# A change to a kernel

A Trainium2 kernel in Tile for eight cores. Each change is traced through the code before it is run; then its result is given, and at the end why.

## The inputs

From the reference program:

~~~python
kernel_name = 'mk_cond_seq_d1_seqx_r2_beb6f3'
def setup_float32(seed: int=0):
    np.random.seed(seed)
    _w = jnp.asarray
    def _rec_inputs():
        import jax
        import jax.numpy as jnp
        _rk = jax.random.key(0)
        x = 1.648e-05 + 1 * jax.random.normal(jax.random.fold_in(_rk, 1), (2, 2048, 576), jnp.float32)
        _lenS = 2048 - jax.random.randint(jax.random.fold_in(_rk, 7), (2,), 0, max(1, 2048 // 4) + 1, jnp.int32)
        _lenS2 = 2048 - jax.random.randint(jax.random.fold_in(_rk, 8), (2,), 0, max(1, 2048 // 4) + 1, jnp.int32)
        cond_1152 = 0.00914911 + 1.00357 * jax.random.normal(jax.random.fold_in(_rk, 11), (2, 576), jnp.float32)
        return (x, cond_1152)
    x, cond_1152 = _rec_inputs()
    def _L0_cond_setup():
        import jax, jax.numpy as jnp
        import numpy as np
        HID = 576
        HEADS = 16
        HD = HID // HEADS
        MLP = int(HID * 4.0)
        def _ln(x, eps, gamma=None, beta=None):
            mu = jnp.mean(x, axis=-1, keepdims=True)
            var = jnp.mean(jnp.square(x - mu), axis=-1, keepdims=True)
            y = (x - mu) / jnp.sqrt(var + eps)
            if gamma is not None:
                y = y * gamma + beta
            return y
        key = jax.random.key(0)
        ks = jax.random.split(key, 12)
        B, N, C = (8, 512, HID)
        s = lambda k, *sh: jax.random.normal(k, sh, dtype=jnp.float32) * 0.02
        return {'x': jax.random.normal(ks[0], (B, N, C), dtype=jnp.float32), 'c': jax.random.normal(ks[1], (B, C), dtype=jnp.float32), 'w_qkv': s(ks[2], C, 3 * C), 'b_qkv': jnp.zeros((3 * C,), jnp.float32), 'w_proj': s(ks[3], C, C), 'b_proj': jnp.zeros((C,), jnp.float32), 'qn_g': jnp.ones((HD,), jnp.float32), 'qn_b': jnp.zeros((HD,), jnp.float32), 'kn_g': jnp.ones((HD,), jnp.float32), 'kn_b': jnp.zeros((HD,), jnp.float32), 'w1': s(ks[4], C, MLP), 'b1': jnp.zeros((MLP,), jnp.float32), 'w2': s(ks[5], MLP, C), 'b2': jnp.zeros((C,), jnp.float32), 'w_ada': s(ks[6], C, 6 * C), 'b_ada': jnp.zeros((6 * C,), jnp.float32)}
    _L0_cond_all = _L0_cond_setup()
    _L0_cond_in = {k: v for k, v in _L0_cond_all.items() if k in ('w_qkv', 'b_qkv', 'w_proj', 'b_proj', 'qn_g', 'qn_b', 'kn_g', 'kn_b', 'w1', 'b1', 'w2', 'b2', 'w_ada', 'b_ada')}
    del _L0_cond_all
    return {'x': x, 'cond_1152': cond_1152, 'L0_cond_w_qkv': _L0_cond_in['w_qkv'], 'L0_cond_b_qkv': _L0_cond_in['b_qkv'], 'L0_cond_w_proj': _L0_cond_in['w_proj'], 'L0_cond_b_proj': _L0_cond_in['b_proj'], 'L0_cond_qn_g': _L0_cond_in['qn_g'], 'L0_cond_qn_b': _L0_cond_in['qn_b'], 'L0_cond_kn_g': _L0_cond_in['kn_g'], 'L0_cond_kn_b': _L0_cond_in['kn_b'], 'L0_cond_w1': _L0_cond_in['w1'], 'L0_cond_b1': _L0_cond_in['b1'], 'L0_cond_w2': _L0_cond_in['w2'], 'L0_cond_b2': _L0_cond_in['b2'], 'L0_cond_w_ada': _L0_cond_in['w_ada'], 'L0_cond_b_ada': _L0_cond_in['b_ada']}
def setup_inputs():
    return {k: jnp.asarray(v).astype(jnp.bfloat16) for k, v in setup_float32(0).items()}
~~~

## The kernel

This version passes the check below. Parts that the changes do not touch are left out, as marked.

~~~python
import numpy as np
import ml_dtypes
import concourse.bass as bass
import concourse.tile as tile
from concourse import mybir
BF = mybir.dt.bfloat16
F32 = mybir.dt.float32
ALU = mybir.AluOpType
ACTF = mybir.ActivationFunctionType
AX = mybir.AxisListType
ET = mybir.EngineType
PSUM = bass.MemoryType.PSUM
GROUPS = [list(range(8))]
C = 576
NT = 16
NCH = 4
CH = 512
NH = 18
SLACK = 400
DBG = print
def input_shard_spec():
    cores = ("core_a", "core_b", "hbm")
    return {
        "x": (None, cores, None),
        "L0_cond_w_ada": (None, cores),
        "L0_cond_b_ada": (cores,),
    }
def kernel(tc, ins, outs):
# ... lines 29 to 33 left out
    qn_g, qn_b, kn_g = ins["L0_cond_qn_g"], ins["L0_cond_qn_b"], ins["L0_cond_kn_g"]
    w1, b1 = ins["L0_cond_w1"], ins["L0_cond_b1"]
    w2, b2 = ins["L0_cond_w2"], ins["L0_cond_b2"]
    w_ada, b_ada = ins["L0_cond_w_ada"], ins["L0_cond_b_ada"]
# ... lines 38 to 48 left out
    d_own = nc.inline_tensor(own_np.astype(bf), name="c_own")
    with (
        tc.tile_pool(name="const", bufs=1) as cst,
        tc.tile_pool(name="bigp", bufs=2) as bigp,
        tc.tile_pool(name="work", bufs=2) as wk,
        tc.tile_pool(name="small", bufs=4) as sm,
        tc.tile_pool(name="pp", bufs=6) as pp,
        tc.tile_pool(name="post", bufs=1) as po,
        tc.tile_pool(name="ps_s", bufs=2, space=PSUM) as ps_s,
        tc.tile_pool(name="ps_o", bufs=1, space=PSUM) as ps_o,
        tc.tile_pool(name="ps_a", bufs=1, space=PSUM) as ps_a,
        tc.tile_pool(name="ps_m", bufs=1, space=PSUM) as ps_m,
    ):
        mbank = ps_m.tile([128, 512], F32, name="mbank")
        mturn = [0]
        def mtile(shape, dt=F32):
            mturn[0] ^= 1
            ap = mbank[0:shape[0], 256 * mturn[0]:256 * mturn[0] + 256]
            if dt != F32:
                ap = ap.bitcast(dt)
            n = int(np.prod(shape[1:]))
            ap = ap[:, 0:n]
            return ap.rearrange("p (a b) -> p a b", b=shape[2]) if len(shape) == 3 else ap
        def atile(shape, dt=F32):
            return ps_a.tile(shape, dt, name="acc", tag="acc")
        def otile(i, shape=(128, CH), dt=F32):
            return ps_o.tile(list(shape), dt, name=f"o{i}", tag=f"o{i}")
        def stile(shape=(128, 2, CH), dt=F32):
            return ps_s.tile(list(shape), dt, name="s", tag="s")
        epsc = cst.tile([128, 4], F32, name="epsc")
# ... lines 79 to 83 left out
        crow = cst.tile([2, 640], BF, name="crow")
        nc.vector.memset(crow[:, 576:640], 0.0)
        nc.scalar.dma_start(out=crow[:, 0:576], in_=cond[:, :])
        cmat = cst.tile([128, 384], BF, name="cmat")
        nc.sync.dma_start(out=cmat[:], in_=d_cm[:, :])
        ident, dsel, bsel = cmat[:, 0:128], cmat[:, 128:256], cmat[0:2, 256:384]
        xown = cst.tile([128, NCH, C], BF, name="xown")
        def load_x(g):
            for b in range(2):
                nc.sync.dma_start(out=xown[64 * b:64 * b + 64, 2 * g:2 * g + 2, :],
                                  in_=x[b, 128 * g:128 * g + 128, :].rearrange("(c t) n -> t c n", t=64))
        load_x(0)
        wada = cst.tile([128, 5, 432], BF, name="wada")
        nc.scalar.dma_start(out=wada[:, 0:4, :], in_=w_ada[0:512, :].rearrange("(k p) n -> p k n", p=128))
        nc.scalar.dma_start(out=wada[0:64, 4, :], in_=w_ada[512:576, :])
        nc.scalar.dma_start(out=wada[64:65, 4, :], in_=b_ada[:].unsqueeze(0))
        pid = nc.sync.partition_id()
        hg = pid // 2
        wq = cst.tile([128, 5, 432], BF, name="wq")
        gsl = bass.ds(hg, 1)
        wqs = w_qkv[0:512, :].rearrange("(k p) (j g n) -> p k g j n", p=128, j=3, g=4)
        for j in range(3):
            nc.sync.dma_start(out=wq[:, 0:4, j * 144:(j + 1) * 144],
                              in_=wqs[:, :, gsl, j, :].rearrange("p k o n -> p k (o n)"))
        nc.sync.dma_start(out=wq[0:64, 4, :].rearrange("p (j n) -> p j n", j=3),
                          in_=w_qkv[512:576, :].rearrange("p (j g n) -> p g j n", j=3, g=4)[:, gsl].rearrange("p o j n -> p (o j) n"))
        nc.sync.dma_start(out=wq[64:65, 4, :].rearrange("p (j n) -> p j n", j=3),
                          in_=b_qkv.rearrange("(j g n) -> g j n", j=3, g=4)[gsl])
        own = cst.tile([2, 1], BF, name="own")
        nc.sync.dma_start(out=own[:], in_=d_own[bass.ds(pid, 1), :, :].rearrange("o a b -> (o a) b"))
        load_x(1)
        gv = cst.tile([1, 3, 128], BF, name="gv")
        nc.gpsimd.memset(gv[:, 0, :], 1.0)
        nc.gpsimd.memset(gv[:, 1, :], 6.0)
        nc.gpsimd.memset(gv[:, 2, :], 0.0)
        for i, v in enumerate((qn_g, kn_g, qn_b)):
            nc.scalar.dma_start(out=gv[:, i, :].rearrange("p (a d) -> p a d", a=2)[:, :, 0:36],
                                in_=v[:].unsqueeze(0).partition_broadcast(2).rearrange("a o d -> o a d"))
        wproj = cst.tile([128, 8, C], BF, name="wproj")
        wps = w_proj.rearrange("(t a d) n -> a d t n", a=2, d=36)
        bpb = cst.tile([128, 2, C], BF, name="bpb")
        w1t = cst.tile([128, 5, 2304], BF, name="w1t")
        w2t = cst.tile([128, NH, C], BF, name="w2t")
        def late_loads():
            last = xT[NCH - 1]
            for w in (bpb, w1t, w2t):
                nc.vector.tensor_copy(out=w[0:1, 0, 0:1], in_=last[0:1, 0, 0, 0:1])
            nc.vector.tensor_copy(out=bpb[0:1, 1, 0:1], in_=last[0:1, 0, 0, 0:1])
            nc.vector.tensor_copy(out=w1t[0:65, 4, 0:1], in_=last[0:65, 0, 0, 0:1])
            for r in (32, 96):
                nc.vector.tensor_copy(out=wproj[r:r + 4, 0, 0:1], in_=last[r:r + 4, 0, 0, 0:1])
                for q in range(2):
                    nc.vector.memset(wproj[r:r + 32, 4 * q:4 * q + 4, :], 0.0)
            nc.sync.dma_start(out=bpb[:, 0, :], in_=b_proj[:].partition_broadcast(128))
            nc.sync.dma_start(out=bpb[:, 1, :], in_=b2[:].partition_broadcast(128))
            for a in range(2):
                nc.sync.dma_start(out=wproj[64 * a:64 * a + 36, :, :], in_=wps[a])
            nc.sync.dma_start(out=w1t[64:65, 4, :], in_=b1[:].unsqueeze(0))
            nc.sync.dma_start(out=w1t[0:64, 4, :], in_=w1[512:576, :])
            for k in range(4):
                nc.sync.dma_start(out=w1t[:, k, :], in_=w1[128 * k:128 * k + 128, :])
            for k in range(0, NH, 6):
                nc.sync.dma_start(out=w2t[:, k:k + 6, :], in_=w2[128 * k:128 * k + 768, :].rearrange("(k p) n -> p k n", p=128))
        halfc = cst.tile([1, 1], F32, name="halfc")
        nc.gpsimd.memset(halfc[:], 0.5)
        mhalf = cst.tile([128, 8], F32, name="mhalf")
        nc.gpsimd.memset(mhalf[:], -0.5)
        xh, knq = [], []
        for i in range(2):
            t = cst.tile([128, 640], BF, name=f"xh{i}")
# ... lines 154 to 156 left out
        def ln_stats(src, width):
            st = sm.tile([128, 2, 6], F32, name="st")
            h = width // 2
            for i in range(2):
                nc.vector.bn_stats(out=st[:, i, :], in_=src[:, i * h:(i + 1) * h])
            mv = sm.tile([128, 2], F32, name="mv")
            nc.vector.bn_aggr(out=mv[:], in_=st[:])
            return mv
        def spin(n):
            w = stile()
            for i in range(n):
                nc.tensor.matmul(w[:, i % 2, 0:384], lhsT=ident, rhs=cmat[:], start=True, stop=True)
        KT = cst.tile([128, 2, 2048], BF, name="KT")
        V = cst.tile([128, NT, 4, 64], BF, name="V")
        nc.gpsimd.memset(V[:, :, :, 37:64], 0.0)
        nc.gpsimd.memset(V[:, :, :, 36:37], 1.0)
        kq = cst.tile([128, 4, 8, 64], BF, name="kq")
        nc.gpsimd.memset(kq[:, :, :, 37:64], 0.0)
        nc.gpsimd.memset(kq[:, :, 4:8, 36:37], 1.0)
        mine = cst.tile([2, 432], BF, name="mine")
        every = cst.tile([2, 8, 432], BF, name="every")
        ev = every[:].rearrange("p r f -> p (r f)")
        xT = [cst.tile([128, 5, 8, 64], BF, name=f"xT{c}") for c in range(NCH)]
        lnr = {}
        def ln_a(c):
            mv = ln_stats(xown[:, c, :], C)
            rs = sm.tile([128, 2], F32, name="rs")
            nc.scalar.activation(rs[:, 0:1], mv[:, 1:2], ACTF.Ln, bias=epsc[:, 0:1])
            nc.scalar.activation(rs[:, 1:2], rs[:, 0:1], ACTF.Exp, scale=-0.5)
            lnr[c] = mv, rs
        def ln_b(c):
            mv, rs = lnr[c]
            nc.vector.tensor_scalar(xh[c % 2][:, 0:C], xown[:, c, :], mv[:, 0:1], rs[:, 1:2], ALU.subtract, ALU.mult)
        xsrc = {}
        def ln_tr(c):
            tp = otile(c % 2, (128, 5, 128), BF)
            for k in range(5):
                nc.tensor.transpose(tp[:, k, :], xh[c % 2][:, k * 128:(k + 1) * 128], ident)
            return tp
        def ln_ev(c, tp, n):
            xs = bigp.tile([128, 4, 2, 5, 64], BF, name="big", tag="big")
            for h in range(n):
                nc.scalar.copy(out=xs[:, h], in_=tp[:].rearrange("p k (b t) -> p b k t", b=2))
            xsrc[c] = xs
        def ln_rep(c, n):
            flat = xsrc[c][:].rearrange("p h b k t -> p h (b k t)")
            src = flat[:, 0:2, :] if n == 2 else flat[:, 0:1, :].to_broadcast([128, 3, 640])
            nc.vector.tensor_copy(out=flat[:, n:4, :], in_=src)
        def send_x(cc, c):
            cc.remote_dma_broadcast_einops(xT[c][:], xsrc[c][:].rearrange("p h b k t -> p (h b) k t"),
                                           remote_sem=cc.sems[c], rearrange="R p S k t -> S p k R t")
            cc.wait_inc(cc.sems[c], 16, acquire=[xT[c][:]])
        QTs = {}
        def new_qt(c):
            QTs[c] = po.tile([128, 2, CH], BF, name="QT", bufs=2)
        ws = cst.tile([128, 5, 432], BF, name="ws")
        def tok(t):
            return xT[t // 4][:].rearrange("p k r t -> p k (r t)")[:, :, (t % 4) * 128:(t % 4) * 128 + 128]
        def proj_part(m, t, lo, n, ks):
            xt = tok(t)
            for k in ks:
                r = 128 if k < 4 else 65
                nc.tensor.matmul(m, lhsT=xt[0:r, k, :], rhs=ws[0:r, k, lo:lo + n], start=k == 0, stop=k == 4)
        def tr(tp, slot, lo):
            for pr in range(2):
                nc.tensor.transpose(tp[:, pr, :], slot[:, lo + 2 * pr:lo + 2 * pr + 2, :].rearrange("p a b -> p (a b)"), ident)
        with (
            tc.manual_schedule(engines={ET.PE, ET.Activation, ET.DVE}),
            tc.collective(replica_groups=GROUPS, shared_outs=[every[:]] + [r[:] for r in xT], sems=5) as cc,
        ):
            ct_ps = mbank[:, 256:512].bitcast(BF)[:, 0:10].rearrange("p (a b) -> p a b", b=2)
            for k in range(5):
                nc.tensor.transpose(ct_ps[:, k, :], crow[:, k * 128:(k + 1) * 128], ident[0:2, 0:2])
            spin(6)
            cneg = cst.tile([128, 10], F32, name="cneg")
            ctf = ct_ps.rearrange("p a b -> p (a b)")
            ce = cst.tile([128, 10], F32, name="ce")
            nc.vector.tensor_scalar(cneg[:], ctf, -1.0, 80.0, ALU.mult, ALU.min)
            nc.scalar.activation(ce[:], cneg[:], ACTF.Exp)
            nc.scalar.activation(cneg[:], ce[:], ACTF.Ln, bias=epsc[:, 3:4])
            nc.scalar.activation(ce[:], cneg[:], ACTF.Exp, scale=-1.0)
            siluT = cst.tile([128, 5, 2], BF, name="siluT")
            nc.vector.tensor_tensor(siluT[:].rearrange("p a b -> p (a b)"), ctf, ce[:], ALU.mult)
            nc.vector.memset(siluT[64:65, 4, :], 1.0)
            mod_ps = atile([2, 432])
            for k in range(5):
                n = 128 if k < 4 else 65
                nc.tensor.matmul(mod_ps[:], lhsT=siluT[0:n, k, :], rhs=wada[0:n, k, :], start=k == 0, stop=k == 4)
            ln_a(0)
            ln_a(1)
            ln_b(0)
            ln_b(1)
            nc.vector.tensor_copy(out=mine[:], in_=mod_ps[:])
            cc.remote_dma_broadcast_einops(every[:], mine[:], remote_sem=cc.sems[4], repeat="R p f -> S p R f")
            cc.wait_inc(cc.sems[4], 16, acquire=[every[:]])
            tp0, tp1 = ln_tr(0), ln_tr(1)
            spin(6)
            ln_ev(0, tp0, 2)
            ln_ev(1, tp1, 2)
            wsum = cst.tile([128, 5, 8], F32, name="wsum")
            wv4 = wq[:, :, 0:288].rearrange("p k (h d) -> p k h d", d=36)
            for lo, hi, r in ((0, 2, 128), (2, 4, 128), (4, 5, 65)):
                nc.vector.tensor_reduce(wsum[0:r, lo:hi], wv4[0:r, lo:hi], axis=AX.X, op=ALU.add)
                nc.vector.tensor_scalar_mul(wsum[0:r, lo:hi], wsum[0:r, lo:hi], 1.0 / 36.0)
            for k in range(5):
                r = 128 if k < 4 else 65
                nc.gpsimd.tensor_tensor(wv4[0:r, k], wv4[0:r, k],
                                        wsum[0:r, k, :].unsqueeze(2).to_broadcast([r, 8, 36]), ALU.subtract)
            ln_rep(0, 2)
            send_x(cc, 0)
            mc_ps = mbank[:, 0:10]
            for j in (1, 0):
                for k in range(5):
                    n = 128 if k < 4 else 64
                    nc.tensor.matmul(mc_ps[0:n, j * 5 + k:j * 5 + k + 1], lhsT=ev[:, j * C + k * 128:j * C + k * 128 + n],
                                     rhs=own[:], start=True, stop=True)
            shT = cst.tile([128, 5], BF, name="shT")
            sc1 = cst.tile([128, 5], F32, name="sc1")
# ... lines 275 to 293 left out
            for u in range(2):
                sp = stile()
                for i in range(2):
                    proj_part(sp[:, i, 0:432], 2 * u + i, 0, 432, range(5))
                sps.append(sp)
            ln_a(2)
            ln_a(3)
            ln_b(2)
            ln_b(3)
            g_ps = mbank[:, 256:260]
            for i in range(3):
                nc.tensor.matmul(g_ps[:, i:i + 1], lhsT=gv[:, i, :], rhs=gv[:, 0, 40:41], start=True, stop=True)
            tp2, tp3 = ln_tr(2), ln_tr(3)
            gain = cst.tile([128, 4], F32, name="gain")
            gg = cst.tile([1, 2, 36], F32, name="gg")
            gst = cst.tile([1, 4], F32, name="gst")
            nc.vector.tensor_copy(out=gain[:, 2:4], in_=g_ps[:, 1:3])
            nc.vector.tensor_scalar(gain[:, 0:1], g_ps[:, 0:1], gain[:, 2:3], 1.0 / 6.0, ALU.mult, ALU.mult)
            nc.vector.tensor_scalar(gain[:, 1:2], gain[:, 3:4], gain[:, 2:3], 1.0 / 6.0, ALU.mult, ALU.mult)
            nc.gpsimd.tensor_tensor(gg[:, 0, :], gv[:, 0, 0:36], gv[:, 1, 0:36], ALU.mult)
            nc.gpsimd.tensor_tensor(gg[:, 1, :], gv[:, 2, 0:36], gv[:, 1, 0:36], ALU.mult)
            nc.gpsimd.tensor_tensor(gg[:, 1, :], gg[:, 1, :], gg[:, 1, :], ALU.mult)
            nc.vector.tensor_reduce(gst[:, 0:1], gg[:, 0, :], axis=AX.X, op=ALU.max, apply_absolute_value=True)
            nc.vector.tensor_reduce(gst[:, 1:2], gg[:, 1, :], axis=AX.X, op=ALU.add)
            nc.gpsimd.tensor_tensor(gst[:, 2:3], gst[:, 1:2], halfc[:], ALU.pow)
            gb16 = cst.tile([1, 128], BF, name="gb16")
            nc.vector.tensor_scalar(gst[:, 3:4], gst[:, 0:1], -6.0, gst[:, 2:3], ALU.mult, ALU.subtract)
            nc.vector.tensor_copy(out=gb16[:], in_=gst[:, 3:4].to_broadcast([1, 128]))
            mb_ps = mbank[:, 264:265]
            nc.tensor.matmul(mb_ps, lhsT=gb16[:], rhs=gv[:, 0, 40:41], start=True, stop=True)
            negm = cst.tile([128, 1], BF, name="negm")
            nc.vector.tensor_copy(out=negm[:], in_=mb_ps)
            nc.vector.tensor_copy(out=kq[:, :, 0:4, 36:37], in_=negm[:].unsqueeze(1).unsqueeze(1).to_broadcast([128, 4, 4, 1]))
            new_qt(0)
            ss, sq = [], []
            for u in range(2):
                sq.append(wk.tile([128, 2, 288], BF, name="hsq"))
                ss.append(sm.tile([128, 2, 16], F32, name="hss"))
                nc.scalar.activation(sq[u][:], sps[u][:, :, 0:288], ACTF.Square)
                nc.vector.tensor_reduce(ss[u][:, 0, :], sq[u][:].rearrange("p i (h d) -> p (i h) d", d=36), axis=AX.X, op=ALU.add)
            for u in range(2):
                nc.scalar.activation(ss[u][:, 1, :], ss[u][:, 0, :], ACTF.Ln, bias=epsc[:, 1:2], scale=1.0 / 36.0)
# ... lines 336 to 354 left out
            for c in (2, 3):
                ln_rep(c, 1)
                send_x(cc, c)
        def evac_k(t, tp):
            nc.vector.tensor_copy(out=KT[:, :, t * 128:(t + 1) * 128], in_=tp)
        def evac_q(t, tp):
            j = t % 4
            nc.vector.tensor_scalar(QTs[t // 4][:, :, j * 128:(j + 1) * 128], tp[:], gain[:, 0:1], gain[:, 1:2],
                                    ALU.mult, ALU.add)
        def norm_pool(sb, dst, n):
            sq = wk.tile([128, n, 36], BF, name="sq")
            nc.vector.tensor_tensor(sq[:], sb, sb, ALU.mult)
            ss = sm.tile([128, 2, n], F32, name="ss")
            nc.vector.tensor_reduce(ss[:, 0, :], sq[:], axis=AX.X, op=ALU.add)
            nc.vector.tensor_scalar(ss[:, 0, :], ss[:, 0, :], 1.0 / 36.0, 1e-5, ALU.mult, ALU.add)
            nc.gpsimd.tensor_tensor(ss[:, 1, :], ss[:, 0, :], mhalf[:, 0:n], ALU.pow)
            nc.gpsimd.tensor_tensor(dst[:, :, 0:36], sb, ss[:, 1, :].unsqueeze(2).to_broadcast([128, n, 36]), ALU.mult)
        def kv_chain(lo, hi):
            done = {}
            end = 0
            for t in range(lo, hi + 2):
                if t < hi:
                    m = atile([128, 288])
                    proj_part(m[:], t, 144, 288, range(0, 3))
                    yield 400, 0, None
                    proj_part(m[:], t, 144, 288, range(3, 5))
                    sb = wk.tile([128, 4, 36], BF, name="ksb")
                    nc.vector.tensor_copy(out=sb[:].rearrange("p a b -> p (a b)"), in_=m[:, 0:144])
                    nc.vector.tensor_copy(out=V[:, t, :, 0:36], in_=m[:, 144:288].rearrange("p (h d) -> p h d", d=36))
                    norm_pool(sb[:], kq[:, t % 4, 4:8], 4)
                    done[t] = yield 270, 0, None
                if t >= lo + 2:
                    u = t - 2
                    yield 0, done[u] + 4300, None
                    tp = mtile([128, 2, 128], BF)
                    tr(tp, kq[:, u % 4], 4)
                    evac_k(u, tp)
                    yield 130, (done[t] + 900 if t < hi else 0), ("kv", u)
                else:
                    yield 0, done[t] + 900, None
        def q_chain(lo, hi):
            done = {}
            for t in range(lo, hi + 2):
                if t < hi:
                    if t % 4 == 0:
                        new_qt(t // 4)
                    m = mtile([128, 144])
                    proj_part(m, t, 0, 144, range(5))
                    sb = wk.tile([128, 4, 36], BF, name="qsb")
                    nc.vector.tensor_copy(out=sb[:].rearrange("p a b -> p (a b)"), in_=m)
                    norm_pool(sb[:], kq[:, t % 4, 0:4], 4)
                    done[t] = yield 330, 0, None
                if t >= lo + 2:
                    u = t - 2
                    yield 0, done[u] + 4300, None
                    tp = mtile([128, 2, 128], BF)
                    tr(tp, kq[:, u % 4], 0)
                    evac_q(u, tp)
                    yield 130, 0, ("q", u)
        def att_s(c, pr, k):
            s = stile()
            qt = QTs[c]
            for h in range(2):
                for a in range(2):
                    nc.tensor.matmul(s[64 * h:64 * h + 64, a, :],
                                     lhsT=KT[64 * a:64 * a + 64, pr, k * 128 + 64 * h:k * 128 + 64 * h + 64],
                                     rhs=qt[64 * a:64 * a + 64, pr, :], start=True, stop=True)
            p = pp.tile([128, 2, CH], BF, name="p")
            nc.scalar.activation(p[:], s[:], ACTF.Exp)
            return p
        def att_pv(o, pr, k, p, first, last):
            for h in range(2):
                for a in range(2):
                    nc.tensor.matmul(o[h][64 * a:64 * a + 64, :], lhsT=V[64 * h:64 * h + 64, k, 2 * pr + a, :],
                                     rhs=p[64 * h:64 * h + 64, a, :], start=first, stop=last, skip_group_check=True)
        oacc = [po.tile([128, CH], F32, name=f"oacc{i}") for i in range(2)]
        def flush(o, pr, first, last):
            acc = oacc[pr]
            if first:
                nc.vector.tensor_copy(out=acc[:], in_=o[0][:])
            else:
                nc.vector.tensor_tensor(acc[:], acc[:], o[0][:], ALU.add)
            if not last:
                nc.vector.tensor_tensor(acc[:], acc[:], o[1][:], ALU.add)
                return None
            ob = po.tile([128, CH], BF, name="ob", bufs=2)
            nc.vector.tensor_tensor(ob[:], acc[:], o[1][:], ALU.add)
            return ob
        def now():
            return bg.pe
        def end_gen(ob, pr, asrc):
            den = mtile([128, 4, 2])
            for q in range(4):
                nc.tensor.matmul(den[:, q, :], lhsT=ob[:, 128 * q:128 * q + 128], rhs=dsel[:, 0:128:64], start=True, stop=True)
            rec = sm.tile([128, 4, 2], F32, name="rec")
            nc.vector.reciprocal(rec[:], den)
            rb = po.tile([128, 4, 2, 64], BF, name="rb", bufs=2)
            nc.gpsimd.tensor_copy(out=rb[:], in_=rec[:].unsqueeze(3).to_broadcast([128, 4, 2, 64]))
            yield 250, now() + 1800, None
            for h in range(2):
                bc = mtile([128, 256])
                for q in range(2):
                    nc.tensor.matmul(bc[:, 128 * q:128 * q + 128], lhsT=rb[:, 2 * h + q].rearrange("p a d -> p (a d)"),
                                     rhs=ident, start=True, stop=True)
                sl = slice(256 * h, 256 * h + 256)
                nc.vector.tensor_tensor(asrc[:, 4 * h:4 * h + 4, pr, :], ob[:, sl].rearrange("p (j t) -> p j t", t=64),
                                        bc.rearrange("p (j t) -> p j t", t=64), ALU.mult)
                yield 130, now() + 0, None
        G = {}
        def mod_gen():
            for name, idx, add1 in (("g1", 2, 0), ("sh2", 3, 0), ("sc2", 4, 1), ("g2", 5, 0)):
                g = cst.tile([128, C], BF, name=name)
                for h in range(2):
                    m = atile([128, 288])
                    nc.tensor.matmul(m[:], lhsT=bsel, rhs=ev[:, idx * C + h * 288:idx * C + (h + 1) * 288], start=True, stop=True)
                    if add1:
                        nc.vector.tensor_scalar_add(g[:, h * 288:(h + 1) * 288], m[:], 1.0)
                    else:
                        nc.vector.tensor_copy(out=g[:, h * 288:(h + 1) * 288], in_=m[:])
                    yield 150, now() + 900, None
                G[name] = g
            nc.gpsimd.tensor_tensor(bpb[:, 0, :], bpb[:, 0, :], G["g1"][:], ALU.mult)
            nc.gpsimd.tensor_tensor(bpb[:, 1, :], bpb[:, 1, :], G["g2"][:], ALU.mult)
            yield 0, now() + 0, None
        recvs = {}
        def a2a_gen(c, asrc):
            recv = po.tile([128, 2, 8, 64], BF, name="recv", bufs=2)
            with tc.collective(replica_groups=GROUPS, shared_outs=[recv[:]], sems=1) as cc:
                cc.remote_dma_broadcast_einops(recv[:], asrc[:], remote_sem=cc.sems[0], rearrange="R p S a t -> S p a R t")
                cc.wait_inc(cc.sems[0], 16, acquire=[recv[:]])
            recvs[c] = recv
            yield 0, 0, None
        def post(c, tail=False):
            recv = recvs[c]
            x1 = po.tile([128, C], F32, name="x1")
            nc.gpsimd.tensor_tensor(x1[:], xown[:, c, :], bpb[:, 0, :], ALU.add)
            for h in range(2):
# ... lines 492 to 500 left out
                y = wk.tile([128, 288], F32, name="y")
# ... lines 502 to 505 left out
            rs = sm.tile([128, 2], F32, name="rs2")
            nc.gpsimd.tensor_scalar_add(rs[:, 0:1], mv[:, 1:2], 1e-6)
            nc.gpsimd.tensor_tensor(rs[:, 1:2], rs[:, 0:1], mhalf[:, 0:1], ALU.pow)
            xn = wk.tile([128, C], BF, name="xn")
# ... lines 510 to 515 left out
            x2T = po.tile([128, 5, 128], BF, name="x2T")
# ... lines 517 to 522 left out
            def w1_mm(dst, g):
                for k in range(5):
                    r = 128 if k < 4 else 65
                    nc.tensor.matmul(dst, lhsT=w1t[0:r, k, g * 128:(g + 1) * 128], rhs=x2T[0:r, k, :],
                                     start=k == 0, stop=k == 4)
            hT = po.tile([128, NH, 128], BF, name="hT")
            if tail:
                for lo in range(0, NH, 8):
                    hi = min(lo + 8, NH)
                    sp = stile((128, 8, 128))
                    for g in range(lo, hi):
                        w1_mm(sp[:, g - lo, :], g)
                    nc.scalar.activation(hT[:, lo:hi, :], sp[:, 0:hi - lo, :], ACTF.Gelu)
                    yield 0, now() + 0, None
            else:
                hpre = po.tile([128, NH, 128], BF, name="hpre")
                for g in range(NH):
                    m = mtile([128, 128])
                    w1_mm(m, g)
                    nc.vector.tensor_copy(out=hpre[:, g, :], in_=m)
                    yield 310, 0, None
                yield 0, now() + 1800, None
                nc.scalar.activation(hT[:], hpre[:], ACTF.Gelu)
                bg.act_busy(4600)
                yield 0, now() + 3600, None
            ot = po.tile([128, C], BF, name="ot", bufs=2)
            gath = bigp.tile([128, 8, C], BF, name="big", tag="big")
            ov = out.rearrange("b (r c t) n -> b c t r n", r=8, c=NCH)
            for h in range(2):
                sl = slice(h * 288, (h + 1) * 288)
                m = otile(h, (128, 288)) if tail else atile([128, 288])
                for k in range(NH):
                    nc.tensor.matmul(m[:], lhsT=hT[:, k, :], rhs=w2t[:, k, sl], start=k == 0, stop=k == NH - 1)
                    if k % 2 == 1:
                        yield 280, now() + 0, None
                y = wk.tile([128, 288], F32, name="y")
# ... lines 559 to 566 left out
        T_S, T_EXP, T_MODE, T_SEM = 265, 905, 108, 180
        class Bg:
            def __init__(self):
                self.q = []
                self.pe = self.act = self.s_free = 0.0
                self.ends = [0.0, 0.0]
                self.mode = 64
                self.marks = set()
            def add(self, gen, delay=0, front=False, chain=None):
                e = [gen, self.pe + delay, None, chain]
                self.q.insert(0, e) if front else self.q.append(e)
            def heads(self):
                seen = set()
                for e in self.q:
                    if e[3] is None or e[3] not in seen:
                        yield e
                    seen.add(e[3])
            def act_busy(self, t):
                self.act = max(self.act, self.pe) + t
            def attn(self, start):
                if self.mode != 64:
                    self.pe += T_MODE
                    self.mode = 64
                self.pe = max(self.pe, start) + T_S
# ... lines 591 to 606 left out
            def fill(self, limit):
                while True:
                    e = next((e for e in self.heads() if e[1] <= self.pe + 50), None)
                    if e is None or self.pe + 280 + (T_MODE if self.mode == 64 else 0) > limit:
                        return
                    self.one(e)
            def until(self, mark):
                while mark not in self.marks:
                    e = next((e for e in self.heads() if e[1] <= self.pe + 50), None)
                    if e is None:
                        e = min(self.heads(), key=lambda e: e[1])
                        self.pe = max(self.pe, e[1])
                    self.one(e)
            def drain(self):
                while self.q:
                    e = next((e for e in self.heads() if e[1] <= self.pe + 50), None)
                    if e is None:
                        e = min(self.heads(), key=lambda e: e[1])
                        self.pe = max(self.pe, e[1])
                    self.one(e)
        bg = Bg()
        late_loads()
        with tc.manual_schedule(engines={ET.PE, ET.Activation}):
            bg.add(kv_chain(4, NT), chain="A")
            bg.add(q_chain(4, 8), chain="Q")
            bg.add(mod_gen(), chain="A")
            for t in range(4):
                bg.marks.add(("kv", t))
            pend = []
            flush_at = [0.0]
            def pv_ready():
                o, pr, k, p, first, last, done, e = pend[0]
                return max(e + T_SEM, flush_at[0] if first else 0)
            def pv_one():
                if pend[0][4]:
                    pend[0][0].extend([otile(0), otile(1)])
                start = pv_ready()
                o, pr, k, p, first, last, done, e = pend.pop(0)
                att_pv(o, pr, k, p, first, last)
                bg.attn(start)
                if last:
                    flush_at[0] = bg.pe + 1900
                    done()
            step = 0
            for c in range(NCH):
                asrc = po.tile([128, 8, 2, 64], BF, name="asrc", bufs=2)
                segs = [(0, 0, 4), (1, 0, 4), (0, 4, 8), (1, 4, 8), (0, 8, 16), (1, 8, 16)] if c == 0 else [(0, 0, 16), (1, 0, 16)]
                if c > 0:
                    for t in range(4 * c, 4 * c + 4):
                        bg.until(("q", t))
                    if c + 1 < NCH:
                        bg.add(q_chain(4 * c + 4, 4 * c + 8), chain="Q")
                DBG(c, int(bg.pe), int(bg.act), len(bg.q))
                for pr, lo, hi in segs:
                    o = []
                    for k in range(lo, hi):
                        bg.until(("kv", k))
                        bg.attn(bg.ends[-2] + T_SEM)
                        p = att_s(c, pr, k)
                        bg.act = max(bg.act, bg.pe + T_SEM) + T_EXP
                        bg.ends.append(bg.act)
                        def done(o=o, pr=pr, lo=lo, hi=hi, c=c, asrc=asrc):
                            ob = flush(o, pr, lo == 0, hi == NT)
                            if ob is not None:
                                bg.add(end_gen(ob, pr, asrc), 1900, front=True)
                                if pr == 1 and c < NCH - 1:
                                    bg.add(a2a_gen(c, asrc), 4200)
                                    bg.add(post(c), 8500, chain="A")
                        pend.append((o, pr, k, p, k == lo, k == hi - 1, done, bg.act))
                        for _ in range(2):
                            if len(pend) >= 5 or (len(pend) >= 3 and pv_ready() <= bg.pe + 300):
                                pv_one()
                        if k % 2:
                            bg.fill(bg.act - T_SEM - T_S - T_MODE + SLACK)
            while pend:
                pv_one()
# ... lines 683 to 688 left out
~~~

## The check

Each version is built for the chip and then run in the instruction-level simulator with its race detector on. The run must end, and the outputs must be finite and agree with the reference within bounds. A version can fail by a data race, a semaphore race, a deadlock, NaN or inf, wrong values, a read of memory that it has not written, or a refusal by the build. The simulator fills memory that was never written with NaN and refuses most reads of bytes that still belong to an earlier tile. Tile gives a tile its slot at its first write; tiles of one tag take their slots in the order in which the code first writes them, while other ready work may be reordered; a deadlock over slots is found when the kernel is built.

## Change 1, to the kernel above

~~~diff
--- before.py
+++ after.py
@@ -92,13 +92,22 @@
             for b in range(2):
                 nc.sync.dma_start(out=xown[64 * b:64 * b + 64, 2 * g:2 * g + 2, :],
                                   in_=x[b, 128 * g:128 * g + 128, :].rearrange("(c t) n -> t c n", t=64))
+        gv = cst.tile([1, 3, 128], BF, name="gv")
+        nc.gpsimd.memset(gv[:, 0, :], 1.0)
+        nc.gpsimd.memset(gv[:, 1, :], 6.0)
+        nc.gpsimd.memset(gv[:, 2, :], 0.0)
+        for i, v in enumerate((qn_g, kn_g, qn_b)):
+            nc.gpsimd.dma_start(out=gv[:, i, :].rearrange("p (a d) -> p a d", a=2)[:, :, 0:36],
+                                in_=v[:].unsqueeze(0).partition_broadcast(2).rearrange("a o d -> o a d"))
         load_x(0)
         wada = cst.tile([128, 5, 432], BF, name="wada")
         nc.scalar.dma_start(out=wada[:, 0:4, :], in_=w_ada[0:512, :].rearrange("(k p) n -> p k n", p=128))
         nc.scalar.dma_start(out=wada[0:64, 4, :], in_=w_ada[512:576, :])
-        nc.scalar.dma_start(out=wada[64:65, 4, :], in_=b_ada[:].unsqueeze(0))
+        nc.gpsimd.dma_start(out=wada[64:65, 4, :], in_=b_ada[:].unsqueeze(0))
         pid = nc.sync.partition_id()
         hg = pid // 2
+        own = cst.tile([2, 1], BF, name="own")
+        nc.sync.dma_start(out=own[:], in_=d_own[bass.ds(pid, 1), :, :].rearrange("o a b -> (o a) b"))
         wq = cst.tile([128, 5, 432], BF, name="wq")
         gsl = bass.ds(hg, 1)
         wqs = w_qkv[0:512, :].rearrange("(k p) (j g n) -> p k g j n", p=128, j=3, g=4)
@@ -109,16 +118,7 @@
                           in_=w_qkv[512:576, :].rearrange("p (j g n) -> p g j n", j=3, g=4)[:, gsl].rearrange("p o j n -> p (o j) n"))
         nc.sync.dma_start(out=wq[64:65, 4, :].rearrange("p (j n) -> p j n", j=3),
                           in_=b_qkv.rearrange("(j g n) -> g j n", j=3, g=4)[gsl])
-        own = cst.tile([2, 1], BF, name="own")
-        nc.sync.dma_start(out=own[:], in_=d_own[bass.ds(pid, 1), :, :].rearrange("o a b -> (o a) b"))
         load_x(1)
-        gv = cst.tile([1, 3, 128], BF, name="gv")
-        nc.gpsimd.memset(gv[:, 0, :], 1.0)
-        nc.gpsimd.memset(gv[:, 1, :], 6.0)
-        nc.gpsimd.memset(gv[:, 2, :], 0.0)
-        for i, v in enumerate((qn_g, kn_g, qn_b)):
-            nc.scalar.dma_start(out=gv[:, i, :].rearrange("p (a d) -> p a d", a=2)[:, :, 0:36],
-                                in_=v[:].unsqueeze(0).partition_broadcast(2).rearrange("a o d -> o a d"))
         wproj = cst.tile([128, 8, C], BF, name="wproj")
         wps = w_proj.rearrange("(t a d) n -> a d t n", a=2, d=36)
         bpb = cst.tile([128, 2, C], BF, name="bpb")
@@ -208,7 +208,7 @@
             cc.wait_inc(cc.sems[c], 16, acquire=[xT[c][:]])
         QTs = {}
         def new_qt(c):
-            QTs[c] = po.tile([128, 2, CH], BF, name="QT", bufs=2)
+            QTs[c] = cst.tile([128, 2, CH], BF, name=f"QT{c}")
         ws = cst.tile([128, 5, 432], BF, name="ws")
         def tok(t):
             return xT[t // 4][:].rearrange("p k r t -> p k (r t)")[:, :, (t % 4) * 128:(t % 4) * 128 + 128]
@@ -227,7 +227,7 @@
             ct_ps = mbank[:, 256:512].bitcast(BF)[:, 0:10].rearrange("p (a b) -> p a b", b=2)
             for k in range(5):
                 nc.tensor.transpose(ct_ps[:, k, :], crow[:, k * 128:(k + 1) * 128], ident[0:2, 0:2])
-            spin(6)
+            spin(10)
             cneg = cst.tile([128, 10], F32, name="cneg")
             ctf = ct_ps.rearrange("p a b -> p (a b)")
             ce = cst.tile([128, 10], F32, name="ce")
@@ -249,8 +249,11 @@
             nc.vector.tensor_copy(out=mine[:], in_=mod_ps[:])
             cc.remote_dma_broadcast_einops(every[:], mine[:], remote_sem=cc.sems[4], repeat="R p f -> S p R f")
             cc.wait_inc(cc.sems[4], 16, acquire=[every[:]])
+            g_ps = mbank[:, 256:260]
+            for i in range(3):
+                nc.tensor.matmul(g_ps[:, i:i + 1], lhsT=gv[:, i, :], rhs=gv[:, 0, 40:41], start=True, stop=True)
             tp0, tp1 = ln_tr(0), ln_tr(1)
-            spin(6)
+            spin(4)
             ln_ev(0, tp0, 2)
             ln_ev(1, tp1, 2)
             wsum = cst.tile([128, 5, 8], F32, name="wsum")
@@ -264,6 +267,27 @@
                                         wsum[0:r, k, :].unsqueeze(2).to_broadcast([r, 8, 36]), ALU.subtract)
             ln_rep(0, 2)
             send_x(cc, 0)
+            gain = cst.tile([128, 4], F32, name="gain")
+            gg = cst.tile([1, 2, 36], F32, name="gg")
+            gst = cst.tile([1, 4], F32, name="gst")
+            nc.vector.tensor_copy(out=gain[:, 2:4], in_=g_ps[:, 1:3])
+            nc.vector.tensor_scalar(gain[:, 0:1], g_ps[:, 0:1], gain[:, 2:3], 1.0 / 6.0, ALU.mult, ALU.mult)
+            nc.vector.tensor_scalar(gain[:, 1:2], gain[:, 3:4], gain[:, 2:3], 1.0 / 6.0, ALU.mult, ALU.mult)
+            nc.gpsimd.tensor_tensor(gg[:, 0, :], gv[:, 0, 0:36], gv[:, 1, 0:36], ALU.mult)
+            nc.gpsimd.tensor_tensor(gg[:, 1, :], gv[:, 2, 0:36], gv[:, 1, 0:36], ALU.mult)
+            nc.gpsimd.tensor_tensor(gg[:, 1, :], gg[:, 1, :], gg[:, 1, :], ALU.mult)
+            nc.vector.tensor_reduce(gst[:, 0:1], gg[:, 0, :], axis=AX.X, op=ALU.max, apply_absolute_value=True)
+            nc.vector.tensor_reduce(gst[:, 1:2], gg[:, 1, :], axis=AX.X, op=ALU.add)
+            nc.gpsimd.tensor_tensor(gst[:, 2:3], gst[:, 1:2], halfc[:], ALU.pow)
+            gb16 = cst.tile([1, 128], BF, name="gb16")
+            nc.vector.tensor_scalar(gst[:, 3:4], gst[:, 0:1], -6.0, gst[:, 2:3], ALU.mult, ALU.subtract)
+            nc.vector.tensor_copy(out=gb16[:], in_=gst[:, 3:4].to_broadcast([1, 128]))
+            mb_ps = mbank[:, 264:265]
+            nc.tensor.matmul(mb_ps, lhsT=gb16[:], rhs=gv[:, 0, 40:41], start=True, stop=True)
+            negm = cst.tile([128, 1], BF, name="negm")
+            nc.vector.tensor_copy(out=negm[:], in_=mb_ps)
+            nc.vector.tensor_copy(out=kq[:, :, 0:4, 36:37], in_=negm[:].unsqueeze(1).unsqueeze(1).to_broadcast([128, 4, 4, 1]))
+            spin(8)
             mc_ps = mbank[:, 0:10]
             for j in (1, 0):
                 for k in range(5):
@@ -300,30 +324,7 @@
             ln_a(3)
             ln_b(2)
             ln_b(3)
-            g_ps = mbank[:, 256:260]
-            for i in range(3):
-                nc.tensor.matmul(g_ps[:, i:i + 1], lhsT=gv[:, i, :], rhs=gv[:, 0, 40:41], start=True, stop=True)
             tp2, tp3 = ln_tr(2), ln_tr(3)
-            gain = cst.tile([128, 4], F32, name="gain")
-            gg = cst.tile([1, 2, 36], F32, name="gg")
-            gst = cst.tile([1, 4], F32, name="gst")
-            nc.vector.tensor_copy(out=gain[:, 2:4], in_=g_ps[:, 1:3])
-            nc.vector.tensor_scalar(gain[:, 0:1], g_ps[:, 0:1], gain[:, 2:3], 1.0 / 6.0, ALU.mult, ALU.mult)
-            nc.vector.tensor_scalar(gain[:, 1:2], gain[:, 3:4], gain[:, 2:3], 1.0 / 6.0, ALU.mult, ALU.mult)
-            nc.gpsimd.tensor_tensor(gg[:, 0, :], gv[:, 0, 0:36], gv[:, 1, 0:36], ALU.mult)
-            nc.gpsimd.tensor_tensor(gg[:, 1, :], gv[:, 2, 0:36], gv[:, 1, 0:36], ALU.mult)
-            nc.gpsimd.tensor_tensor(gg[:, 1, :], gg[:, 1, :], gg[:, 1, :], ALU.mult)
-            nc.vector.tensor_reduce(gst[:, 0:1], gg[:, 0, :], axis=AX.X, op=ALU.max, apply_absolute_value=True)
-            nc.vector.tensor_reduce(gst[:, 1:2], gg[:, 1, :], axis=AX.X, op=ALU.add)
-            nc.gpsimd.tensor_tensor(gst[:, 2:3], gst[:, 1:2], halfc[:], ALU.pow)
-            gb16 = cst.tile([1, 128], BF, name="gb16")
-            nc.vector.tensor_scalar(gst[:, 3:4], gst[:, 0:1], -6.0, gst[:, 2:3], ALU.mult, ALU.subtract)
-            nc.vector.tensor_copy(out=gb16[:], in_=gst[:, 3:4].to_broadcast([1, 128]))
-            mb_ps = mbank[:, 264:265]
-            nc.tensor.matmul(mb_ps, lhsT=gb16[:], rhs=gv[:, 0, 40:41], start=True, stop=True)
-            negm = cst.tile([128, 1], BF, name="negm")
-            nc.vector.tensor_copy(out=negm[:], in_=mb_ps)
-            nc.vector.tensor_copy(out=kq[:, :, 0:4, 36:37], in_=negm[:].unsqueeze(1).unsqueeze(1).to_broadcast([128, 4, 4, 1]))
             new_qt(0)
             ss, sq = [], []
             for u in range(2):
@@ -359,7 +360,7 @@
             nc.vector.tensor_copy(out=KT[:, :, t * 128:(t + 1) * 128], in_=tp)
         def evac_q(t, tp):
             j = t % 4
-            nc.vector.tensor_scalar(QTs[t // 4][:, :, j * 128:(j + 1) * 128], tp[:], gain[:, 0:1], gain[:, 1:2],
+            nc.vector.tensor_scalar(QTs[t // 4][:, :, j * 128:(j + 1) * 128], tp, gain[:, 0:1], gain[:, 1:2],
                                     ALU.mult, ALU.add)
         def norm_pool(sb, dst, n):
             sq = wk.tile([128, n, 36], BF, name="sq")
@@ -369,48 +370,46 @@
             nc.vector.tensor_scalar(ss[:, 0, :], ss[:, 0, :], 1.0 / 36.0, 1e-5, ALU.mult, ALU.add)
             nc.gpsimd.tensor_tensor(ss[:, 1, :], ss[:, 0, :], mhalf[:, 0:n], ALU.pow)
             nc.gpsimd.tensor_tensor(dst[:, :, 0:36], sb, ss[:, 1, :].unsqueeze(2).to_broadcast([128, n, 36]), ALU.mult)
-        def kv_chain(lo, hi):
-            done = {}
-            end = 0
-            for t in range(lo, hi + 2):
-                if t < hi:
-                    m = atile([128, 288])
-                    proj_part(m[:], t, 144, 288, range(0, 3))
-                    yield 400, 0, None
-                    proj_part(m[:], t, 144, 288, range(3, 5))
-                    sb = wk.tile([128, 4, 36], BF, name="ksb")
-                    nc.vector.tensor_copy(out=sb[:].rearrange("p a b -> p (a b)"), in_=m[:, 0:144])
-                    nc.vector.tensor_copy(out=V[:, t, :, 0:36], in_=m[:, 144:288].rearrange("p (h d) -> p h d", d=36))
-                    norm_pool(sb[:], kq[:, t % 4, 4:8], 4)
-                    done[t] = yield 270, 0, None
-                if t >= lo + 2:
-                    u = t - 2
-                    yield 0, done[u] + 4300, None
-                    tp = mtile([128, 2, 128], BF)
-                    tr(tp, kq[:, u % 4], 4)
-                    evac_k(u, tp)
-                    yield 130, (done[t] + 900 if t < hi else 0), ("kv", u)
-                else:
-                    yield 0, done[t] + 900, None
-        def q_chain(lo, hi):
-            done = {}
-            for t in range(lo, hi + 2):
+        def qkv_chain(lo, hi):
+            done, rstd = {}, {}
+            rows = {}
+            for t in range(lo, hi + 3):
                 if t < hi:
                     if t % 4 == 0:
                         new_qt(t // 4)
-                    m = mtile([128, 144])
-                    proj_part(m, t, 0, 144, range(5))
-                    sb = wk.tile([128, 4, 36], BF, name="qsb")
-                    nc.vector.tensor_copy(out=sb[:].rearrange("p a b -> p (a b)"), in_=m)
-                    norm_pool(sb[:], kq[:, t % 4, 0:4], 4)
-                    done[t] = yield 330, 0, None
-                if t >= lo + 2:
-                    u = t - 2
-                    yield 0, done[u] + 4300, None
-                    tp = mtile([128, 2, 128], BF)
-                    tr(tp, kq[:, u % 4], 0)
-                    evac_q(u, tp)
-                    yield 130, 0, ("q", u)
+                    m = atile([128, 432])
+                    proj_part(m[:], t, 0, 432, range(0, 3))
+                    yield 630, 0, None
+                    proj_part(m[:], t, 0, 432, range(3, 5))
+                    sb = wk.tile([128, 8, 36], BF, name="qks", bufs=4)
+                    nc.vector.tensor_copy(out=sb[:].rearrange("p a b -> p (a b)"), in_=m[:, 0:288])
+                    nc.vector.tensor_copy(out=V[:, t, :, 0:36], in_=m[:, 288:432].rearrange("p (h d) -> p h d", d=36))
+                    sq = wk.tile([128, 8, 36], BF, name="sq")
+                    nc.gpsimd.tensor_tensor(sq[:], sb[:], sb[:], ALU.mult)
+                    ss = sm.tile([128, 2, 8], F32, name="ss")
+                    nc.vector.tensor_reduce(ss[:, 0, :], sq[:], axis=AX.X, op=ALU.add)
+                    rows[t] = sb, ss
+                    done[t] = yield 420, 0, None
+                u = t - 2
+                if lo <= u < hi:
+                    yield 0, done[u] + 3000, None
+                    sb, ss = rows[u]
+                    nc.scalar.activation(ss[:, 1, :], ss[:, 0, :], ACTF.Ln, bias=epsc[:, 1:2], scale=1.0 / 36.0)
+                    nc.scalar.activation(ss[:, 0, :], ss[:, 1, :], ACTF.Exp, scale=-0.5)
+                    bg.act_busy(350)
+                    rstd[u] = bg.act
+                    nc.gpsimd.tensor_tensor(kq[:, u % 4, :, 0:36], sb[:],
+                                            ss[:, 0, :].unsqueeze(2).to_broadcast([128, 8, 36]), ALU.mult)
+                u = t - 3
+                if lo <= u < hi:
+                    yield 0, rstd[u] + 1200, None
+                    tp = mtile([128, 4, 128], BF)
+                    tr(tp[:, 0:2], kq[:, u % 4], 4)
+                    tr(tp[:, 2:4], kq[:, u % 4], 0)
+                    evac_k(u, tp[:, 0:2])
+                    evac_q(u, tp[:, 2:4])
+                    yield 260, 0, ("kv", u)
+                yield 0, (done[t] + 1000 if t < hi else 0), None
         def att_s(c, pr, k):
             s = stile()
             qt = QTs[c]
@@ -442,7 +441,7 @@
             return ob
         def now():
             return bg.pe
-        def end_gen(ob, pr, asrc):
+        def end_gen(ob, pr, asrc, c):
             den = mtile([128, 4, 2])
             for q in range(4):
                 nc.tensor.matmul(den[:, q, :], lhsT=ob[:, 128 * q:128 * q + 128], rhs=dsel[:, 0:128:64], start=True, stop=True)
@@ -460,6 +459,9 @@
                 nc.vector.tensor_tensor(asrc[:, 4 * h:4 * h + 4, pr, :], ob[:, sl].rearrange("p (j t) -> p j t", t=64),
                                         bc.rearrange("p (j t) -> p j t", t=64), ALU.mult)
                 yield 130, now() + 0, None
+            if pr == 1 and c < NCH - 1:
+                bg.add(a2a_gen(c, asrc), 0)
+                bg.add(post(c), 4500, chain="A")
         G = {}
         def mod_gen():
             for name, idx, add1 in (("g1", 2, 0), ("sh2", 3, 0), ("sc2", 4, 1), ("g2", 5, 0)):
@@ -535,7 +537,7 @@
                     nc.scalar.activation(hT[:, lo:hi, :], sp[:, 0:hi - lo, :], ACTF.Gelu)
                     yield 0, now() + 0, None
             else:
-                hpre = po.tile([128, NH, 128], BF, name="hpre")
+                hpre = hT
                 for g in range(NH):
                     m = mtile([128, 128])
                     w1_mm(m, g)
@@ -543,6 +545,7 @@
                     yield 310, 0, None
                 yield 0, now() + 1800, None
                 nc.scalar.activation(hT[:], hpre[:], ACTF.Gelu)
+                nc.scalar.preload_act_table_set("natural_log_exp_and_others")
                 bg.act_busy(4600)
                 yield 0, now() + 3600, None
             ot = po.tile([128, C], BF, name="ot", bufs=2)
@@ -627,8 +630,7 @@
         bg = Bg()
         late_loads()
         with tc.manual_schedule(engines={ET.PE, ET.Activation}):
-            bg.add(kv_chain(4, NT), chain="A")
-            bg.add(q_chain(4, 8), chain="Q")
+            bg.add(qkv_chain(4, NT), chain="A")
             bg.add(mod_gen(), chain="A")
             for t in range(4):
                 bg.marks.add(("kv", t))
@@ -651,11 +653,6 @@
             for c in range(NCH):
                 asrc = po.tile([128, 8, 2, 64], BF, name="asrc", bufs=2)
                 segs = [(0, 0, 4), (1, 0, 4), (0, 4, 8), (1, 4, 8), (0, 8, 16), (1, 8, 16)] if c == 0 else [(0, 0, 16), (1, 0, 16)]
-                if c > 0:
-                    for t in range(4 * c, 4 * c + 4):
-                        bg.until(("q", t))
-                    if c + 1 < NCH:
-                        bg.add(q_chain(4 * c + 4, 4 * c + 8), chain="Q")
                 DBG(c, int(bg.pe), int(bg.act), len(bg.q))
                 for pr, lo, hi in segs:
                     o = []
@@ -668,10 +665,7 @@
                         def done(o=o, pr=pr, lo=lo, hi=hi, c=c, asrc=asrc):
                             ob = flush(o, pr, lo == 0, hi == NT)
                             if ob is not None:
-                                bg.add(end_gen(ob, pr, asrc), 1900, front=True)
-                                if pr == 1 and c < NCH - 1:
-                                    bg.add(a2a_gen(c, asrc), 4200)
-                                    bg.add(post(c), 8500, chain="A")
+                                bg.add(end_gen(ob, pr, asrc, c), 1900, front=True, chain="E")
                         pend.append((o, pr, k, p, k == lo, k == hi - 1, done, bg.act))
                         for _ in range(2):
                             if len(pend) >= 5 or (len(pend) >= 3 and pv_ready() <= bg.pe + 300):
~~~

### Trace

**Step 1. The hunks.**
- Loads: `gv` with its memsets moves up and its DMAs go to gpsimd. `wada[64:65, 4]` goes to gpsimd. `own` moves ahead of `wq`.
- `new_qt`: four const tiles `QT0..QT3` replace a two-slot tag.
- `spin(10)`, `spin(4)` and a new `spin(8)`, all on tag `s`.
- The `g_ps`, `gain`, `negm` block moves earlier, in `mbank` columns 256 to 264.
- `evac_q` takes `tp` bare.
- `qkv_chain` replaces `kv_chain` and `q_chain`: tags `acc`, `qks` (4), `sq`, `ss`, and `mbank`.
- - `end_gen` gets `c`, is itself under chain "E", and queues `a2a_gen` and `post`.
- `hpre = hT`, plus an activation table preload.
- The main loop loses the `("q", t)` waits.

**Step 2. Loads.** `gv` is written by three memsets and then three DMAs into columns 0:36 and 64:100 of each row. Column 40 keeps 1.0 in row 0, which `rhs=gv[:, 0, 40:41]` needs. Tile tracks memset, DMA and matmul on the one tile. A plain DMA from gpsimd is legal, and no cast occurs, since source and target are bf16. `own` uses `pid`, which is computed on sync just above its new place. All of this closes by tracked dependencies.

**Step 3. The moved gain block.** Does `g_ps` overwrite live data? `ct_ps` held `mbank[:, 256:512]`. Its last reader is the `siluT` multiply, issued on DVE before `mod_ps`, so the new matmuls come after it and Tile orders them through `mbank`. Every matmul there has `start=True, stop=True`, so clearing the bank's bits harms no open sum. `mc_ps` (columns 0:10) follows and likewise does not accumulate over several matmuls.

Can the fixed queues block each other? PE: `g_ps`, transposes, `spin(4)`, `mb_ps`, `spin(8)`, `mc_ps`. DVE: `mine`, the `wsum` work, `ln_rep(0, 2)`, then `gain`, `gst`, `gb16`. The `mb_ps` matmul waits for `gb16`. That waits for gpsimd's `gg` and pow, and for `ln_rep`, which waits for `ln_ev` on ACT, which waits for `ln_tr` earlier on PE. Nothing in that chain needs a later PE instruction. `gst[:, 2:3]` needs `halfc`, set before the collective. `kq` gets its memsets before `negm` writes column 36. No cycle results.

**Step 4. Spins.** Each takes one `s` slot of two and has no reader, so the slot frees after its own matmuls. `sps` takes two slots later; spin tiles are done by then in PE order.

**Step 5. `qkv_chain`, trips.** The range is 4 to 18.
- t=4: `new_qt(1)`, projection, `rows[4]`; u=2 and u=1 are both below `lo`.
- t=6: normalises 4.
- t=7: normalises 5, transposes 4, with `rstd[4]` set one trip before.
- t=12: `new_qt(3)`, normalises 10, transposes 9.
- t=16: normalises 14, transposes 13. t=17: 15 and 14. t=18: transposes 15 only.

Every dictionary read has its key. Marks `("kv", 4..15)` all appear.

Slots: `sb(t)` lives until the normalisation in trip t+2, so three are live against `bufs=4`. `ss` also has three live against four. `sq` is read at once by the reduce. `kq[:, u % 4]` is written in trip u+2, read by `tr` in u+3 and rewritten in u+6. No slot wait needs a later instruction.

**Step 6. Shapes and banks.** `atile([128, 432])` is 1728 bytes, inside one 2 KiB bank. The sum is split by a yield, but only chain "A" uses `acc`, and only its head runs. `mtile([128, 4, 128], BF)` bitcasts 256 fp32 columns to 512 bf16, exactly n=512. Each transpose writes 128 adjacent bf16 elements from a word boundary, the case where the Trainium skill's PSUM page says each element lands in place. `mtile` returns an AP, so bare `tp` in `evac_q` is an AP, as `evac_k` already takes. `evac_q` is called in `qkv_chain`.

Columns: `ws` has q 0:144, k 144:288, v 288:432. `sb` heads 0:4 are q and 4:8 are k, matching `kq` and the `tr` offsets 4 and 0. V takes 288:432. Only 0:36 of `kq` is rewritten, so `negm` and the ones survive.

**Step 7. Rsqrt on ACT.** `ss[:, 0]` is a sum of squares; Ln uses scale 1/36 and `epsc[:, 1:2]`, the same call as the prologue's. Exp with -0.5 gives the reciprocal root. Gpsimd reads only SBUF. Ln waits for DVE, gpsimd and a projection issued earlier, so ACT's fixed order has no cycle.

**Step 8. Removed `("q", t)` waits.** Chunk 1 reads `QT1`. In chunk 0 `until(("kv", 15))` forces all trips through u=15, and each mark follows both `evac_k` and `evac_q` in code. All three later QT tiles are therefore emitted before chunk 1.

**Step 9. Chain "E" with `front=True`.** Can pr 1's `end_gen` overtake pr 0's, so that `a2a_gen` sends an `asrc` whose pr 0 half is unwritten? `heads` shows only the first entry of a chain, so an insertion at the front does block an unfinished pr 0. In chunk 0 the two `done` calls are 8 steps apart, about 7240 ns at 905 per exp. pr 0 needs 1900, its first part, 1800, then two parts, with fills on every odd k. By the model `pe` trails `act` by roughly 1100 and fill needs about 541, so the fills do run. If pr 0 were still one or two parts short, it stays ahead of `a2a_gen` in `self.q` and its ready time has passed, so it finishes first. Only a pr 0 not started in 8 steps would go wrong. Later chunks have 16 steps. `one` is left out; the append from inside a generator goes to the end of `q`.

**Step 10. `post` after `a2a`.** `a2a_gen` is queued with delay 0, `post` with 4500 and later in the list, so `recvs[c]` is set first.

**Step 11. `hpre = hT`.** DVE fills `hT`, then Gelu maps it onto itself with identical patterns. The next `post` is later in chain "A", so its first write follows the previous w2 matmuls in PE order. The preload names a set that the Trainium skill's ScalarE page lists; whether the builder offers that call is not printed.

**Step 12. Space.** QT adds 4096 bytes, `hpre` returns 4608, `qks` and `sq` add under 3 KiB. Growth is small.

**Step 13. Weighing.** No certain fault stands. The riskiest new access is the `asrc` read queued by `end_gen`; the queue order in `fill`, which takes the first ready head, closes it. What remains open is the preload call and unseen `one`. The forecast is a pass.

Verdict before the run: it passes the check (chance of passing: 77 in 100).

### Result

The version passed the check.

## Why change 1 passed

A near version read memory that it had not written, or went out of bounds:

~~~text
concourse.bass_interp.WorkerFailure: Worker process crashed during simulation: 1 (exit code 1), 3 (exit code 1)
Worker 1 raised RuntimeError: Attempt to read data for sbuf tensor asrc_478 (id: 66) accessed memory that's partially uninitialized
(The other workers' errors are in this exception's `raised`, and on stderr.)
~~~

From that version to this one:

~~~diff
--- before.py
+++ after.py
@@ -442,5 +442,5 @@
         def now():
             return bg.pe
-        def end_gen(ob, pr, asrc):
+        def end_gen(ob, pr, asrc, c):
             den = mtile([128, 4, 2])
             for q in range(4):
@@ -460,4 +460,7 @@
                                         bc.rearrange("p (j t) -> p j t", t=64), ALU.mult)
                 yield 130, now() + 0, None
+            if pr == 1 and c < NCH - 1:
+                bg.add(a2a_gen(c, asrc), 0)
+                bg.add(post(c), 4500, chain="A")
         G = {}
         def mod_gen():
@@ -663,8 +666,5 @@
                             ob = flush(o, pr, lo == 0, hi == NT)
                             if ob is not None:
-                                bg.add(end_gen(ob, pr, asrc), 1900, front=True)
-                                if pr == 1 and c < NCH - 1:
-                                    bg.add(a2a_gen(c, asrc), 4200)
-                                    bg.add(post(c), 8500, chain="A")
+                                bg.add(end_gen(ob, pr, asrc, c), 1900, front=True, chain="E")
                         pend.append((o, pr, k, p, k == lo, k == hi - 1, done, bg.act))
                         for _ in range(2):
~~~

The place most easily broken is the send of `asrc`. `a2a_gen` reads all of `asrc[:]`, while two `end_gen` runs, `pr` 0 and 1, write its halves in two parts each.

The rule comes from the code: `fill` takes the first head with `e[1] <= self.pe + 50`, so a delay orders nothing. In the near version `done` queued `a2a_gen` with delay 4200 and `end_gen` with 1900. `end_gen` yields `now() + 1800` after its first part. If that part ran more than about 500 ns late, the send was ready while `end_gen` still waited, and `fill` could emit it ahead of the writes. The message, a read of `asrc_478` "partially uninitialized", fits; likely the missing blocks are those of `pr` 1, which the message does not say.

Now `bg.add(a2a_gen(c, asrc), 0)` stands after the last yield of `end_gen`, under `pr == 1`, so both `pr` 1 parts precede the send on any timing. Chain "E" lets only one `end_gen` advance. An unfinished `pr` 0 would come next, ahead of the appended send. A `pr` 0 not yet started would still lose at its 1800 wait; the eight or more attention steps in between are what exclude that.

On a chip. No chip run of this version is shown, and a pass in the simulator leaves that open.

The trace in hindsight. Step 9 decided it: it picked the `asrc` read and asked whether the send could precede a half. Its numbers recount: 8 × 905 = 7240; the limit is `bg.act` − 153, so 280 + 108 + 153 = 541; and 1365 − 265 = 1100.

It examined `pr` 0 only. Step 13 credits "the queue order in `fill`"; that covers `pr` 0, while `pr` 1's half, likely the one lost in the near run, is closed by `bg.add(a2a_gen(c, asrc), 0)` after the loop.

Steps 3, 5, 6, 8 and 12 hold on recounting. Step 9 rested on the left-out `one`. The result settles two open doubts: the build accepts `preload_act_table_set`, and the unseen `one` does no harm here.

To carry over. Where generators are emitted by modelled times, check that a consumer is queued by its producer's last act and not by a delay; then check every other producer of the same tile, here the other `pr`, on its own.
